# A change to a kernel

A Trainium2 kernel in raw Bass for eight cores. Each change is traced through the code before it is run; then its result is given, and at the end why.

## The inputs

From the reference program:

~~~python
kernel_name = 'mk_seq_postln_d1_jaxref_r4_d6ad85'
_drawn_inputs = setup_inputs
def setup_inputs(seed: int=0):
    np.random.seed(seed)
    _w = jnp.asarray
    def _L0_attn_setup():
        import jax, jax.numpy as jnp
        import numpy as np
        B, S, D = (8, 512, 256)
        key = jax.random.key(seed)
        kx, kw, kb = jax.random.split(key, 3)
        x = jax.random.normal(kx, (B, S, D), dtype=jnp.float32)
        W = jax.random.normal(kw, (3 * D, D), dtype=jnp.float32) * (1.0 / np.sqrt(D))
        b = jax.random.normal(kb, (3 * D,), dtype=jnp.float32) * 0.01
        return {'x': x, 'W': W, 'b': b}
    _L0_attn_in = _L0_attn_setup()
    def _L0_ffn_setup():
        import jax, jax.numpy as jnp
        import numpy as np
        EMB = 256
        FF = 4 * EMB
        def _ternary(w):
            scale = jnp.maximum(jnp.mean(jnp.abs(w)), 1e-08)
            w_t = jnp.clip(jnp.round(w / scale), -1.0, 1.0)
            return w + jax.lax.stop_gradient(w_t - w)
        key = jax.random.key(seed)
        kx, k1, k2, kb1, kb2 = jax.random.split(key, 5)
        x = jax.random.normal(kx, (4, 512, EMB), dtype=jnp.float32)
        lim1 = 1.0 / np.sqrt(EMB)
        lim2 = 1.0 / np.sqrt(FF)
        W1 = jax.random.uniform(k1, (FF, EMB), jnp.float32, -lim1, lim1)
        b1 = jax.random.uniform(kb1, (FF,), jnp.float32, -lim1, lim1)
        W2 = jax.random.uniform(k2, (EMB, FF), jnp.float32, -lim2, lim2)
        b2 = jax.random.uniform(kb2, (EMB,), jnp.float32, -lim2, lim2)
        return {'x': x, 'W1': W1, 'b1': b1, 'W2': W2, 'b2': b2}
    _L0_ffn_in = _L0_ffn_setup()
    _d = {'L0_attn_x': _L0_attn_in['x'], 'L0_attn_W': _L0_attn_in['W'], 'L0_attn_b': _L0_attn_in['b'], 'L0_ffn_W1': _L0_ffn_in['W1'], 'L0_ffn_b1': _L0_ffn_in['b1'], 'L0_ffn_W2': _L0_ffn_in['W2'], 'L0_ffn_b2': _L0_ffn_in['b2']}
    _x0 = _d['L0_attn_x']
    _d['L0_attn_x'] = jax.random.normal(jax.random.fold_in(jax.random.key(seed), 1), (8, 1024, 256), dtype=_x0.dtype)
    del _x0
    return _d
def setup_inputs(seed=0):
    import zlib
    import numpy as np
    out = dict(_drawn_inputs(seed))
    spreads = {}
    factors = {'L0_attn_b': 4.936, 'L0_ffn_b1': 23.028, 'L0_ffn_b2': 64.0}
    for name, (base, spread) in spreads.items():
        noise = np.random.default_rng([zlib.crc32(name.encode()), seed]).standard_normal(out[name].shape)
        drawn = base * np.exp(spread * noise) if base else spread * noise
        out[name] = jnp.asarray(drawn.astype(out[name].dtype))
    for name, factor in factors.items():
        out[name] = (out[name] * factor).astype(out[name].dtype)
    return out
~~~

## The kernel

This version passes the check below. Parts that the changes do not touch are left out, as marked.

~~~python
from contextlib import ExitStack
import concourse.bass as bass
from concourse import mybir
ALU = mybir.AluOpType
ACT = mybir.ActivationFunctionType
F32 = mybir.dt.float32
F32R = mybir.dt.float32r
AX_X = mybir.AxisListType.X
CORES = 8
P = 128
HALF = 512
LN_EPS = 1e-5
MIN_SCALE = 1e-8
W1, W2 = 0, 1
def postln_block_kernel(nc, x, x_t, w_qk, w_v, cols, rows, w1_t, w2_t, out):
    S, D = x.shape
    DC = D // P
    TILES = S // P
    NH = S // HALF
    TPH = HALF // P
    FF = w1_t.shape[2]
    FC = FF // P
    U = NH * FC
    DV = D + 2
    SCALE = 1.0 / D
    L = 2 * TILES
    assert D & (D - 1) == 0 and NH == 2 and DC == 2 and TILES == 8 and FC == 8
    PIECES = [(0, HALF // 2), (HALF // 2, HALF), (HALF, S)]
    def pieces_for(last_column):
        return len([a for a, _ in PIECES if a < last_column])
    with ExitStack() as ctx:
        def sb(name, shape, dt=F32):
            return ctx.enter_context(nc.sbuf_tensor(name, shape, dt))
        def sem(name):
            return ctx.enter_context(nc.semaphore(name))
        ones = sb("ones", [P, P])
        neg_half, eps, zero = sb("neg_half", [P, 1]), sb("eps", [P, 1]), sb("zero", [P, 1])
        gelu_of_zero = sb("gelu_of_zero", [P, 1])
        column = sb("column", [P, FC + P])
        b1_col, identity = column[:, 0:FC], column[:, FC:]
        b2_row = sb("b2_row", [P, D])
        bqk = sb("bqk", [P, DC])
        g_bias, v_bias = sb("g_bias", [P, DC]), sb("v_bias", [P, DV])
        m_hi, m_lo = sb("m_hi", [P, DC, D], F32R), sb("m_lo", [P, DC, D], F32R)
        wv_hi, wv_lo = sb("wv_hi", [P, DC, DV], F32R), sb("wv_lo", [P, DC, DV], F32R)
        w1 = sb("w1", [P, DC, FF], F32R)
        w2 = sb("w2", [P, FC, D], F32R)
        tern = [w1[:].rearrange("p a b -> p (a b)"), w2[:].rearrange("p a b -> p (a b)")]
        PARTS = 4
        PART = D * FF // P // PARTS
        abs_part, part_sum = sb("abs_part", [P, 2, PARTS]), sb("part_sum", [P, 2, 2])
        scale, cut = sb("scale", [P, 2]), sb("cut", [P, 2])
        CONSTS = 6
        xt_hi, xt_lo = sb("xt_hi", [P, DC, S], F32R), sb("xt_lo", [P, DC, S], F32R)
        g_hi, g_lo = sb("g_hi", [P, DC, S], F32R), sb("g_lo", [P, DC, S], F32R)
        v_scaled, v_hl = sb("v_scaled", [P, D]), sb("v_hl", [P, TILES, 2, D], F32R)
        p_f = sb("p_f", [P, 2, S])
        p_hi, p_lo = sb("p_hi", [P, TILES, S], F32R), sb("p_lo", [P, TILES, S], F32R)
        x1 = sb("x1", [P, TILES, D])
        s_max, s_bias = sb("s_max", [P, TILES]), sb("s_bias", [P, TILES])
        p_sum, p_rsum = sb("p_sum", [P, TILES]), sb("p_rsum", [P, TILES])
        stats, mean_var = sb("stats", [P, L, 6]), sb("mean_var", [P, L, 2])
        var_eps, neg_mean = sb("var_eps", [P, L]), sb("neg_mean", [P, L])
        rstd, shift = sb("rstd", [P, L]), sb("shift", [P, L])
        xt_raw = p_f[:].rearrange("p h (c n) -> p h c n", c=DC)
        h_f = p_f[:].rearrange("p a (c n) -> p (a c) n", n=HALF)
        RH = 4
        with ExitStack() as early:
            def sb_early(name, shape):
                return early.enter_context(nc.sbuf_tensor(name, shape, F32))
            abs_w = sb_early("abs_w", [P, 2, D * FF // P])
            wqk = sb_early("wqk", [P, DC, 2 * D + 2])
            wv_raw = sb_early("wv_raw", [P, DC, D])
            tern_raw = sb_early("tern_raw", [P, 2, D * FF // P])
            v_f = sb_early("v_f", [P, TILES, DV])
        wq, bq_bk, wk = wqk[:, :, 0:D], wqk[:, :, D:D + 2], wqk[:, :, D + 2:]
# ... lines 77 to 79 left out
        def second_half_in(p_part):
            return p_part[:].rearrange("p a (b n) -> p (a b) n", n=HALF)[:, 0:FC, :]
        h_hi, h_lo = [h0_hi[:], second_half_in(p_hi)], [h0_lo[:], second_half_in(p_lo)]
        psum = ctx.enter_context(nc.psum_tensor("psum", [P, 8, HALF], F32))
        SCORE_PAIRS = 3
        def ps_scores(j):
            return psum[:, 2 * (j % SCORE_PAIRS):2 * (j % SCORE_PAIRS) + 2, :]
        ps_m = psum[:, 0:DC, 0:D + 2]
        ps_bias = psum[:, 2, 0:2 * DC].rearrange("p (c z) -> p c z", z=2)
        ps_g = [psum[:, bank, :] for bank in (4, 5, 7, 6)]
        ps_v = [psum[:, bank, 0:DV] for bank in (6, 7, 2, 7, 6, 7, 6, 7)]
        ps_sums = psum[:, 6, 0:2]
        ACC = [7, 4, 6, 5, 7, 4, 6, 7, 4, 6, 7, 4, 6, 7, 4, 6]
        ps_acc = [psum[:, bank, :] for bank in ACC]
        def used_before(k):
            return max([n + 1 for n in range(k) if ACC[n] == ACC[k]])
        ps_t = psum[:, 2:2 + DC, :]
        UP = [0, 1, 5]
        ps_h = [psum[:, UP[u % len(UP)], :] for u in range(U)]
        wqk_loaded = [sem(f"wqk_loaded{f}") for f in range(DC)]
        wv_loaded, bv_loaded, b2_loaded, cols_loaded = sem("wv_loaded"), sem("bv_loaded"), sem("b2_loaded"), sem("cols_loaded")
        xt_loaded = [sem(f"xt_loaded{n}") for n in range(len(PIECES))]
        tern_loaded = [sem("w1_loaded"), sem("w2_loaded")]
        x_loaded = [sem(f"x_loaded{h}") for h in range(NH)]
        out_stored = sem("out_stored")
        const_set, bqk_set, dot_set = sem("const_set"), sem("bqk_set"), sem("dot_set")
        m_psum, bias_psum = sem("m_psum"), sem("bias_psum")
        m_hi_act, m_hi_dve, m_lo_set = sem("m_hi_act"), sem("m_hi_dve"), sem("m_lo_set")
        wv_hi_set, wv_lo_set, wb_hi_set, wb_lo_set, bias_set = sem("wv_hi_set"), sem("wv_lo_set"), sem("wb_hi_set"), sem("wb_lo_set"), sem("bias_set")
        sign_set, abs_set, abs_summed, abs_psum = sem("sign_set"), sem("abs_set"), sem("abs_summed"), sem("abs_psum")
        scale_set, cut_set, tern_set = sem("scale_set"), sem("cut_set"), sem("tern_set")
        xt_hi_set, xt_lo_set = sem("xt_hi_set"), sem("xt_lo_set")
        g_psum, g_hi_set, g_lo_set = sem("g_psum"), sem("g_hi_set"), sem("g_lo_set")
        v_psum, v_taken, v_scaled_set = sem("v_psum"), sem("v_taken"), sem("v_scaled_set")
# ... lines 114 to 121 left out
        b2_added = sem("b2_added")
# ... lines 123 to 127 left out
        def norms_by_act(count):
            return len([k for k in range(count) if k not in NORM_BY_DVE])
        def wait_normed(engine, count):
            engine.wait_ge(normed_act, norms_by_act(count))
            engine.wait_ge(normed_dve, count - norms_by_act(count))
        block = ctx.enter_context(nc.Block())
        @block.sync
        def _(sp):
            for f in range(DC):
                sp.dma_start(wqk[:, f, :], w_qk[:, f, :]).then_inc(wqk_loaded[f], 16)
            for n, (a, b) in enumerate(PIECES):
                half, first = a // HALF, a % HALF
                some = slice(first, first + b - a)
                sp.dma_start(xt_raw[:, half, :, some], x_t[half, :, :, some]).then_inc(xt_loaded[n], 16)
                if n == 1:
                    sp.dma_start(wv_raw[:], w_v).then_inc(wv_loaded, 16)
            sp.dma_start(v_bias[:, 0:D], rows[:, 0:D].broadcast_to([P, D])).then_inc(bv_loaded, 16)
            sp.dma_start(tern_raw[:, W1, :], w1_t.rearrange("p a b -> p (a b)")).then_inc(tern_loaded[W1], 16)
            sp.dma_start(tern_raw[:, W2, :], w2_t.rearrange("p a b -> p (a b)")).then_inc(tern_loaded[W2], 16)
            for h in range(NH):
                tiles = slice(h * TPH, (h + 1) * TPH)
                sp.dma_start(x1[:, tiles, :], x_view[:, tiles, :]).then_inc(x_loaded[h], 16)
            sp.dma_start(column[:], cols).then_inc(cols_loaded, 16)
            sp.dma_start(b2_row[:], rows[:, D:].broadcast_to([P, D])).then_inc(b2_loaded, 16)
            stores = 0
            for tiles in STORES:
                wait_normed(sp, TILES + tiles.stop)
                sp.dma_start(out_view[:, tiles, :], x1[:, tiles, :]).then_inc(out_stored, 16)
                stores += 1
            sp.wait_ge(out_stored, 16 * stores)
        @block.tensor
        def _(pe):
            def products(dst, terms, start=True, stop=True):
                for n, (lhs, rhs) in enumerate(terms):
                    last = nc.tensor.matmul(dst, lhs, rhs, start=start and n == 0,
                                            stop=stop and n == len(terms) - 1)
                return last
            def split_terms(l_hi, l_lo, r_hi, r_lo):
                return [(l_lo, r_hi), (l_hi, r_lo), (l_hi, r_hi)]
            def setup():
                pe.wait_ge(const_set, 1)
                for n in range(WARM_UP):
                    products(psum[:, 7, 0:P], [(ones[:], ones[:])])
                for f in range(DC):
                    pe.wait_ge(wqk_loaded[f], 16)
                    for c in range(DC):
                        last = nc.tensor.matmul(ps_m[:, c, :], wk[:, f, c * P:(c + 1) * P], wq_b[:, f, :],
                                                start=f == 0, stop=f == DC - 1)
                last.then_inc(m_psum, 1)
                for c in range(DC):
                    last = products(ps_bias[:, c, :], [(wq[:, f, c * P:(c + 1) * P], bq_bk[:, f, :])
                                                       for f in range(DC)])
                last.then_inc(bias_psum, 1)
            def values(j):
                rows_j = slice(j * P, (j + 1) * P)
                pe.wait_ge(xt_lo_set, pieces_for((j + 1) * P))
                if j == 0:
                    pe.wait_ge(wv_lo_set, 1)
                    pe.wait_ge(wb_lo_set, 1)
                elif j == 2:
                    pe.wait_ge(bias_set, 1)
                elif j == 3:
                    pe.wait_ge(v_taken, 2)
                elif j == TPH:
                    pe.wait_ge(scale_set, W1 + 1)
                elif j > TPH:
                    pe.wait_ge(g_lo_set, min(DC + j - TPH, NH * DC))
                    if j == TILES - 1:
                        pe.wait_ge(v_taken, j - 1)
                products(ps_v[j], [t for k in range(DC) for t in split_terms(
                    xt_hi[:, k, rows_j], xt_lo[:, k, rows_j], wv_hi[:, k, :], wv_lo[:, k, :])]).then_inc(v_psum, 1)
            def g_unit(u):
                half, c = u // DC, u % DC
                pe.wait_ge(xt_lo_set, pieces_for((half + 1) * HALF))
                if half:
                    pe.wait_ge(v_taken, TPH + c)
                columns = slice(half * HALF, (half + 1) * HALF)
                m_c = slice(c * P, (c + 1) * P)
                for k in range(DC):
                    if u == 0:
                        pe.wait_ge([m_hi_act, m_hi_dve][k], 1)
                    products(ps_g[u], [(m_hi[:, k, m_c], part[:, k, columns]) for part in (xt_lo, xt_hi)],
                             start=k == 0, stop=False)
                for k in range(DC):
                    if u == 0:
                        pe.wait_ge(m_lo_set, k + 1)
                    last = nc.tensor.matmul(ps_g[u], m_lo[:, k, m_c], xt_hi[:, k, columns], start=False,
                                            stop=k == DC - 1)
                last.then_inc(g_psum, 1)
            def scores(j):
                rows_j = slice(j * P, (j + 1) * P)
                if j % TPH == 0:
                    pe.wait_ge(g_lo_set, DC * (j // TPH + 1))
                if j == 0:
                    pe.wait_ge(xt_lo_set, len(PIECES))
                if j == 1:
                    pe.wait_ge(v_taken, 3)
                if j >= SCORE_PAIRS:
                    pe.wait_ge(exp_done, j - SCORE_PAIRS + 1)
                for half in range(NH):
                    columns = slice(half * HALF, (half + 1) * HALF)
                    last = products(ps_scores(j)[:, half, :], [t for k in range(DC) for t in split_terms(
                        g_hi[:, k, rows_j], g_lo[:, k, rows_j], xt_hi[:, k, columns], xt_lo[:, k, columns])])
                last.then_inc(s_psum, 1)
            def totals(n):
                if n == W1:
                    pe.wait_ge(bqk_set, 2)
                pe.wait_ge(abs_summed, n + 1)
                pe.wait_ge(v_taken, [1, 7][n])
                products(ps_sums, [(ones[:], part_sum[:, n, :])]).then_inc(abs_psum, 1)
            def mix_part(i, js):
                rows_i = slice(i * P, (i + 1) * P)
                if 0 in js:
                    if i == 0:
                        pe.wait_ge(v_taken, TILES)
                    elif i == 2:
                        pe.wait_ge(scale_set, W2 + 1)
# ... lines 245 to 262 left out
            def mix(i):
                mix_part(i, range(TILES))
            def first_mixes():
                for js in (range(TILES - 3), [TILES - 3], [TILES - 2], [TILES - 1]):
                    for i in range(FIRST):
                        mix_part(i, js)
            def transpose_half(half):
                wait_normed(pe, TPH * (half + 1))
                if half:
                    pe.wait_ge(t_lo_set, DC)
                else:
                    pe.wait_ge(cols_loaded, 16)
                    pe.wait_ge(exp_done, TILES)
                for c in range(DC):
                    for i in range(TPH):
                        last = nc.tensor.transpose(ps_t[:, c, i * P:(i + 1) * P],
                                                   x1[:, half * TPH + i, c * P:(c + 1) * P], identity[:])
                    last.then_inc(t_psum, 1)
            def up(u):
                half, f = u // FC, u % FC
                if f == 0:
                    pe.wait_ge(t_lo_set, DC * (half + 1))
                if u == 0:
                    pe.wait_ge(tern_set, 2 * PARTS)
                if u == 2:
                    pe.wait_ge(acc_free, 4)
                if u >= len(UP):
                    pe.wait_ge(gelu_done, u - len(UP) + 1)
                products(ps_h[u], [(w1[:, k, f * P:(f + 1) * P], part[:, half, k, :])
                                   for part in (x1t_lo, x1t_hi) for k in range(DC)]).then_inc(h_psum, 1)
            def down_part(t, fs):
# ... lines 294 to 303 left out
                if FC - 1 in fs:
                    last.then_inc(acc_psum, 1)
            def down(t):
                down_part(t, range(FC))
            def ups(units):
                for u in units:
                    up(u)
            setup()
            g_unit(0); g_unit(1)
            values(0); values(1); values(2)
            scores(0); values(3)
            totals(W1); scores(1)
            values(4); g_unit(2); scores(2)
            g_unit(3); values(5); scores(3)
# ... lines 318 to 335 left out
        def _(act):
            def xt_high(n):
                a, b = PIECES[n]
                act.wait_ge(xt_loaded[n], 16)
                nc.scalar.activation(xt_hi[:, :, a:b], xt_raw[:, a // HALF, :, a % HALF:a % HALF + b - a],
                                     ACT.Copy).then_inc(xt_hi_set, 1)
            def setup():
                xt_high(0)
                xt_high(1)
                act.wait_ge(wv_loaded, 16)
                nc.scalar.activation(wv_hi[:, :, 0:D], wv_raw[:], ACT.Copy).then_inc(wv_hi_set, 1)
                act.wait_ge(m_psum, 1)
                nc.scalar.activation(m_hi[:, 0, :], ps_m[:, 0, 0:D], ACT.Copy, scale=SCALE).then_inc(m_hi_act, 1)
                xt_high(2)
            def sign(n):
                act.wait_ge(tern_loaded[n], 16)
                nc.scalar.activation(tern[n], tern_raw[:, n, :], ACT.Sign).then_inc(sign_set, 1)
            def sums(n, parts):
                act.wait_ge(tern_loaded[n], 16)
                for k in parts:
                    some = slice(k * PART, (k + 1) * PART)
# ... lines 357 to 370 left out
            def p_high(j):
                act.wait_ge(exp_done, j + 1)
                nc.scalar.activation(p_hi[:, j, :], p_f[:, j % 2, :], ACT.Copy).then_inc(p_hi_set, 1)
            def v_high(j):
                act.wait_ge(rsum_set, j + 1)
                nc.scalar.activation(v_hl[:, j, 0, :], v_f[:, j, 0:D], ACT.Copy,
                                     scale=p_rsum[:, j:j + 1]).then_inc(v_hi_set, 1)
            def normalise(k):
                i = k % TILES
                act.wait_ge(shift_set, norms_by_act(k + 1))
                nc.scalar.activation(x1[:, i, :], x1[:, i, :], ACT.Identity, bias=shift[:, k:k + 1],
                                     scale=rstd[:, k:k + 1]).then_inc(normed_act, 1)
            def t_high(half):
                act.wait_ge(tern_set, 2 * PARTS)
                for c in range(DC):
                    act.wait_ge(t_psum, DC * half + c + 1)
                    nc.scalar.activation(x1t_hi[:, half, c, :], ps_t[:, c, :], ACT.Copy).then_inc(t_hi_set, 1)
# ... lines 388 to 395 left out
            def h_high(u):
                act.wait_ge(gelu_done, u + 1)
                act.wait_ge(acc_psum, TILES if u >= FC else 1)
                nc.scalar.activation(h_hi[u // FC][:, u % FC, :], h_f[:, u % RH, :], ACT.Copy).then_inc(h_hi_act, 1)
            def load_gelu():
                act.wait_ge(const_set, CONSTS)
                nc.scalar.activation(gelu_of_zero[:], zero[:], ACT.Gelu)
# ... lines 403 to 447 left out
        def _(dve):
            def xt_low(n):
                a, b = PIECES[n]
                dve.wait_ge(xt_hi_set, n + 1)
                nc.vector.tensor_tensor(xt_lo[:, :, a:b], xt_raw[:, a // HALF, :, a % HALF:a % HALF + b - a],
                                        xt_hi[:, :, a:b].bitcast(F32), ALU.subtract).then_inc(xt_lo_set, 1)
            def setup():
                nc.vector.memset(ones[:], 1.0).then_inc(const_set, 1)
                nc.vector.memset(neg_half[:], -0.5).then_inc(const_set, 1)
                nc.vector.memset(eps[:], LN_EPS).then_inc(const_set, 1)
                nc.vector.memset(zero[:], 0.0).then_inc(const_set, 1)
                nc.vector.memset(part_sum[:], 0.0).then_inc(const_set, 1)
                nc.vector.memset(v_bias[:, D:DV], 0.0).then_inc(const_set, 1)
                for f in range(DC):
                    dve.wait_ge(wqk_loaded[f], 16)
                nc.vector.tensor_tensor(bqk[:], bq_bk[:, :, 0], bq_bk[:, :, 1], ALU.mult).then_inc(bqk_set, 1)
                dve.wait_ge(const_set, CONSTS)
                dve.wait_ge(bqk_set, 1)
                nc.vector.tensor_reduce(part_sum[:, W1, 1:2], bqk[:], AX_X, ALU.add).then_inc(bqk_set, 1)
                xt_low(0)
                xt_low(1)
                dve.wait_ge(m_psum, 1)
                nc.vector.tensor_scalar(m_hi[:, 1, :], ps_m[:, 1, 0:D], SCALE, None, ALU.mult).then_inc(m_hi_dve, 1)
                dve.wait_ge(m_hi_act, 1)
                dve.wait_ge(m_hi_dve, 1)
                for k in range(DC):
                    nc.vector.scalar_tensor_tensor(m_lo[:, k, :], ps_m[:, k, 0:D], SCALE, m_hi[:, k, :].bitcast(F32),
                                                   ALU.mult, ALU.subtract).then_inc(m_lo_set, 1)
                nc.vector.tensor_scalar(wv_hi[:, :, D:DV], ps_m[:, :, D:D + 2], SCALE, None, ALU.mult).then_inc(wb_hi_set, 1)
                dve.wait_ge(wb_hi_set, 1)
                nc.vector.scalar_tensor_tensor(wv_lo[:, :, D:DV], ps_m[:, :, D:D + 2], SCALE,
                                               wv_hi[:, :, D:DV].bitcast(F32), ALU.mult, ALU.subtract).then_inc(wb_lo_set, 1)
                dve.wait_ge(bias_psum, 1)
                nc.vector.tensor_scalar(g_bias[:], ps_bias[:, :, 1], SCALE, None, ALU.mult).then_inc(bias_set, 1)
                dve.wait_ge(wv_hi_set, 1)
                nc.vector.tensor_tensor(wv_lo[:, :, 0:D], wv_raw[:], wv_hi[:, :, 0:D].bitcast(F32),
                                        ALU.subtract).then_inc(wv_lo_set, 1)
            def dot_bias():
                dve.wait_ge(abs_psum, W1 + 1)
                nc.vector.tensor_scalar(v_bias[:, D:D + 1], ps_sums[:, 1:2], SCALE, None, ALU.mult).then_inc(dot_set, 1)
                dve.wait_ge(dot_set, 1)
                dve.wait_ge(v_taken, 3)
                nc.vector.tensor_scalar(v_f[:, 0:3, D], v_f[:, 0:3, D], v_bias[:, D:D + 1], None,
                                        ALU.add).then_inc(dot_set, 1)
            def take_values(j):
                if j == 0:
                    dve.wait_ge(bv_loaded, 16)
                    dve.wait_ge(const_set, CONSTS)
                dve.wait_ge(v_psum, j + 1)
                nc.vector.tensor_tensor(v_f[:, j, :], ps_v[j], v_bias[:], ALU.add).then_inc(v_taken, 1)
            def g_low(u):
                half, c = u // DC, u % DC
                columns = slice(half * HALF, (half + 1) * HALF)
                dve.wait_ge(g_hi_set, u + 1)
                nc.vector.scalar_tensor_tensor(g_lo[:, c, columns], ps_g[u], g_bias[:, c:c + 1],
                                               g_hi[:, c, columns].bitcast(F32), ALU.add, ALU.subtract).then_inc(g_lo_set, 1)
            def abs_sums(n):
                dve.wait_ge(abs_set, PARTS * (n + 1))
                nc.vector.tensor_reduce(part_sum[:, n, 0:1], abs_part[:, n, :], AX_X, ALU.add).then_inc(abs_summed, 1)
            def thresholds(n):
                dve.wait_ge(abs_psum, n + 1)
                nc.vector.tensor_scalar(scale[:, n:n + 1], ps_sums[:, 0:1], 1.0 / (D * FF), MIN_SCALE,
                                        ALU.mult, ALU.max).then_inc(scale_set, 1)
                dve.wait_ge(scale_set, n + 1)
                nc.vector.tensor_scalar(cut[:, n:n + 1], scale[:, n:n + 1], 0.5, None, ALU.mult).then_inc(cut_set, 1)
            def ternary(n, part):
                dve.wait_ge(cut_set, n + 1)
                dve.wait_ge(sign_set, n + 1)
                some = slice(part * PART, (part + 1) * PART)
                nc.vector.scalar_tensor_tensor(tern[n][:, some], abs_w[:, n, some], cut[:, n:n + 1],
                                               tern[n][:, some].bitcast(F32), ALU.is_gt, ALU.mult).then_inc(tern_set, 1)
            def row_max(j):
                dve.wait_ge(s_psum, j + 1)
                nc.vector.tensor_reduce(s_max[:, j:j + 1], ps_scores(j).rearrange("p a n -> p (a n)"),
                                        AX_X, ALU.max, negate=True).then_inc(max_set, 1)
            def exp_bias(j):
                t = v_f[:, j, D:D + 1]
                if j == 0:
                    dve.wait_ge(dot_set, 2)
                dve.wait_ge(v_taken, j + 1)
                dve.wait_ge(max_set, j + 1)
                nc.vector.scalar_tensor_tensor(s_bias[:, j:j + 1], s_max[:, j:j + 1], t, t,
                                               ALU.subtract, ALU.add).then_inc(bias_ready, 1)
            def softmax_sums(j):
                dve.wait_ge(exp_done, j + 1)
                nc.vector.reciprocal(p_rsum[:, j:j + 1], p_sum[:, j:j + 1]).then_inc(rsum_set, 1)
            def p_low(j):
                dve.wait_ge(p_hi_set, j + 1)
                nc.vector.tensor_tensor(p_lo[:, j, :], p_f[:, j % 2, :], p_hi[:, j, :].bitcast(F32),
                                        ALU.subtract).then_inc(p_lo_set, 1)
            def add_low(k):
                i = k % TILES
# ... lines 540 to 551 left out
            def norm_stats(k):
                dve.wait_ge(acc_free, k + 1)
                nc.vector.bn_stats(stats[:, k, :], x1[:, k % TILES, :]).then_inc(stats_set, 1)
            def mean_variance(k):
                dve.wait_ge(stats_set, k + 1)
                nc.vector.bn_aggr(mean_var[:, k, :], stats[:, k, :]).then_inc(mv_set, 1)
# ... lines 558 to 572 left out
            def h_high(u):
                dve.wait_ge(gelu_done, u + 1)
                dve.wait_ge(acc_psum, TILES if u >= FC else 1)
                nc.vector.tensor_copy(h_hi[u // FC][:, u % FC, :], h_f[:, u % RH, :]).then_inc(h_hi_dve, 1)
            def h_low(u):
                if u in H_HIGH_ACT:
                    dve.wait_ge(h_hi_act, len([n for n in H_HIGH_ACT if n <= u]))
                else:
                    dve.wait_ge(h_hi_dve, len([n for n in range(u + 1) if n not in H_HIGH_ACT]))
                nc.vector.tensor_tensor(h_lo[u // FC][:, u % FC, :], h_f[:, u % RH, :],
                                        h_hi[u // FC][:, u % FC, :].bitcast(F32), ALU.subtract).then_inc(h_lo_set, 1)
            def h_halves(units):
                for n, u in enumerate(units):
# ... lines 586 to 588 left out
                        h_low(u - 1)
                h_low(units[-1])
            setup()
            xt_low(2)
            g_low(0)
            g_low(1)
            take_values(0)
            take_values(1)
            take_values(2)
            abs_sums(W1)
            for j in range(TILES):
                row_max(j)
                if j:
                    softmax_sums(j - 1)
                else:
                    dot_bias()
                exp_bias(j)
                if j == 0:
                    take_values(3)
                    thresholds(W1)
                    ternary(W1, 0)
                if j == 5:
# ... lines 611 to 660 left out
        def _(pool):
            def v_low(j):
                pool.wait_ge(rsum_set, j + 1)
                if j:
                    pool.wait_ge(v_lo_set, j)
                nc.gpsimd.tensor_tensor(v_scaled[:], v_f[:, j, 0:D], p_rsum[:, j:j + 1].broadcast_to([P, D]),
                                        ALU.mult).then_inc(v_scaled_set, 1)
                pool.wait_ge(v_hi_set, j + 1)
                pool.wait_ge(v_scaled_set, j + 1)
                nc.gpsimd.tensor_tensor(v_hl[:, j, 1, :], v_scaled[:], v_hl[:, j, 0, :].bitcast(F32),
                                        ALU.subtract).then_inc(v_lo_set, 1)
            def norm_factors(k):
                with_shift = k not in NORM_BY_DVE
                pool.wait_ge(mv_set, k + 1)
                nc.gpsimd.tensor_tensor(var_eps[:, k:k + 1], mean_var[:, k, 1:2], eps[:], ALU.add).then_inc(eps_set, 1)
                if with_shift:
                    nc.gpsimd.tensor_tensor(neg_mean[:, k:k + 1], zero[:], mean_var[:, k, 0:1], ALU.subtract)
                pool.wait_ge(eps_set, k + 1)
                nc.gpsimd.tensor_tensor(rstd[:, k:k + 1], var_eps[:, k:k + 1], neg_half[:], ALU.pow).then_inc(rstd_set, 1)
                if with_shift:
                    pool.wait_ge(rstd_set, k + 1)
                    nc.gpsimd.tensor_tensor(shift[:, k:k + 1], neg_mean[:, k:k + 1], rstd[:, k:k + 1],
                                            ALU.mult).then_inc(shift_set, 1)
            def add_b2(half):
                pool.wait_ge(t_psum, DC * (half + 1))
                if half == 0:
                    pool.wait_ge(b2_loaded, 16)
                for i in range(half * TPH, (half + 1) * TPH):
                    nc.gpsimd.tensor_tensor(x1[:, i, :], x1[:, i, :], b2_row[:], ALU.add).then_inc(b2_added, 1)
            pool.wait_ge(const_set, CONSTS)
            for j in range(TILES):
                v_low(j)
            for k in range(6):
                norm_factors(k)
            add_b2(0)
            for k in range(6, 8):
                norm_factors(k)
            add_b2(1)
            for k in range(8, L):
                norm_factors(k)
WARM_UP = 5
FIRST = 3
H_HIGH_ACT = [3, 5, 6, 7, 9, 11, 13, 15]
NORM_BY_DVE = [3, 7, 12, 13, 14, 15]
STORES = [slice(a, b) for a, b in ((0, 2), (2, 4), (4, 6), (6, 7), (7, 8))]
_INS = ["x", "x_t", "w_qk", "w_v", "cols", "rows", "w1_t", "w2_t"]
def kernel(L0_attn_x, L0_attn_W, L0_attn_b, L0_ffn_W1, L0_ffn_b1, L0_ffn_W2, L0_ffn_b2):
    import numpy as np
    import concourse.bacc as bacc
    from concourse import mybir as _mybir
    from concourse.bass_utils import run_bass_kernel_spmd as run
    x, W, b, W1_, b1, W2_, b2 = (np.asarray(a) for a in (
        L0_attn_x, L0_attn_W, L0_attn_b, L0_ffn_W1, L0_ffn_b1, L0_ffn_W2, L0_ffn_b2))
    B, S, D = x.shape
    FF = W1_.shape[0]
    DC, FC, TILES, NH = D // P, FF // P, S // P, S // HALF
    assert B == CORES
    def chunks(a, n):
        return a.reshape(n, P, -1).transpose(1, 0, 2)
    shared = {
        "w_qk": chunks(np.concatenate([W[:D], b[:D, None], b[D:2 * D, None], W[D:2 * D]], axis=1), DC),
        "w_v": chunks(W[2 * D:].T, DC),
        "cols": np.concatenate([b1.reshape(FC, P).T, np.eye(P, dtype=x.dtype)], axis=1),
        "rows": np.concatenate([b[2 * D:], b2]).reshape(1, 2 * D),
        "w1_t": chunks(W1_.T, DC),
        "w2_t": chunks(W2_.T, FC),
    }
    x_t = x.reshape(B, P, NH, TILES // NH, DC, P).transpose(0, 2, 5, 4, 3, 1).reshape(B, NH, P, DC, HALF)
    shared = {n: np.ascontiguousarray(a) for n, a in shared.items()}
    in_maps = [{f"in_{n}": a for n, a in {
        **shared, "x": np.ascontiguousarray(x[c]), "x_t": np.ascontiguousarray(x_t[c])}.items()} for c in range(CORES)]
    nc = bacc.Bacc("TRN2", target_bir_lowering=False, num_devices=CORES)
    args = [nc.dram_tensor(f"in_{n}", in_maps[0][f"in_{n}"].shape, _mybir.dt.from_np(in_maps[0][f"in_{n}"].dtype),
                           kind="ExternalInput").ap() for n in _INS]
    out = nc.dram_tensor("out_0", (S, D), _mybir.dt.from_np(x.dtype), kind="ExternalOutput").ap()
    postln_block_kernel(nc, *args, out)
    r = run(nc, in_maps, core_ids=list(range(CORES)))
    return np.stack([r.results[c]["out_0"] for c in range(CORES)])
~~~

## The check

Each version is built for the chip and then run in the instruction-level simulator with its race detector on. The run must end, and the outputs must be finite and agree with the reference within bounds. A version can fail by a data race, a semaphore race, a deadlock, NaN or inf, wrong values, a read of memory that it has not written, or a refusal by the build. The simulator fills memory that was never written with NaN and refuses most reads of bytes that still belong to an earlier tile.

## Change 1, to the kernel above

~~~diff
--- before.py
+++ after.py
@@ -12,7 +12,7 @@
 LN_EPS = 1e-5
 MIN_SCALE = 1e-8
 W1, W2 = 0, 1
-def postln_block_kernel(nc, x, x_t, w_qk, w_v, cols, rows, w1_t, w2_t, out):
+def postln_block_kernel(nc, x, x_t, w_qk, w_v, cols, w1_t, w2_t, out):
     S, D = x.shape
     DC = D // P
     TILES = S // P
@@ -25,7 +25,6 @@
     SCALE = 1.0 / D
     L = 2 * TILES
     assert D & (D - 1) == 0 and NH == 2 and DC == 2 and TILES == 8 and FC == 8
-    PIECES = [(0, HALF // 2), (HALF // 2, HALF), (HALF, S)]
     def pieces_for(last_column):
         return len([a for a, _ in PIECES if a < last_column])
     with ExitStack() as ctx:
@@ -36,11 +35,12 @@
         ones = sb("ones", [P, P])
         neg_half, eps, zero = sb("neg_half", [P, 1]), sb("eps", [P, 1]), sb("zero", [P, 1])
         gelu_of_zero = sb("gelu_of_zero", [P, 1])
-        column = sb("column", [P, FC + P])
-        b1_col, identity = column[:, 0:FC], column[:, FC:]
-        b2_row = sb("b2_row", [P, D])
+        column = sb("column", [P, FC + P + D])
+        b1_col, identity, b2_row = column[:, 0:FC], column[:, FC:FC + P], column[:, FC + P:]
+        wv_in = sb("wv_in", [P, DC * D + DV])
+        wv_raw, v_bias = wv_in[:, 0:DC * D].rearrange("p (c d) -> p c d", c=DC), wv_in[:, DC * D:]
         bqk = sb("bqk", [P, DC])
-        g_bias, v_bias = sb("g_bias", [P, DC]), sb("v_bias", [P, DV])
+        g_bias = sb("g_bias", [P, DC])
         m_hi, m_lo = sb("m_hi", [P, DC, D], F32R), sb("m_lo", [P, DC, D], F32R)
         wv_hi, wv_lo = sb("wv_hi", [P, DC, DV], F32R), sb("wv_lo", [P, DC, DV], F32R)
         w1 = sb("w1", [P, DC, FF], F32R)
@@ -49,8 +49,9 @@
         PARTS = 4
         PART = D * FF // P // PARTS
         abs_part, part_sum = sb("abs_part", [P, 2, PARTS]), sb("part_sum", [P, 2, 2])
+        dot_sum = sb("dot_sum", [P, 2])
         scale, cut = sb("scale", [P, 2]), sb("cut", [P, 2])
-        CONSTS = 6
+        CONSTS = 7
         xt_hi, xt_lo = sb("xt_hi", [P, DC, S], F32R), sb("xt_lo", [P, DC, S], F32R)
         g_hi, g_lo = sb("g_hi", [P, DC, S], F32R), sb("g_lo", [P, DC, S], F32R)
         v_scaled, v_hl = sb("v_scaled", [P, D]), sb("v_hl", [P, TILES, 2, D], F32R)
@@ -62,7 +63,9 @@
         stats, mean_var = sb("stats", [P, L, 6]), sb("mean_var", [P, L, 2])
         var_eps, neg_mean = sb("var_eps", [P, L]), sb("neg_mean", [P, L])
         rstd, shift = sb("rstd", [P, L]), sb("shift", [P, L])
-        xt_raw = p_f[:].rearrange("p h (c n) -> p h c n", c=DC)
+        def xt_raw(n):
+            a, b = PIECES[n]
+            return p_f[:].rearrange("p h n -> p (h n)")[:, DC * a:DC * b].rearrange("p (c n) -> p c n", c=DC)
         h_f = p_f[:].rearrange("p a (c n) -> p (a c) n", n=HALF)
         RH = 4
         with ExitStack() as early:
@@ -70,7 +73,6 @@
                 return early.enter_context(nc.sbuf_tensor(name, shape, F32))
             abs_w = sb_early("abs_w", [P, 2, D * FF // P])
             wqk = sb_early("wqk", [P, DC, 2 * D + 2])
-            wv_raw = sb_early("wv_raw", [P, DC, D])
             tern_raw = sb_early("tern_raw", [P, 2, D * FF // P])
             v_f = sb_early("v_f", [P, TILES, DV])
         wq, bq_bk, wk = wqk[:, :, 0:D], wqk[:, :, D:D + 2], wqk[:, :, D + 2:]
@@ -87,7 +89,8 @@
         ps_m = psum[:, 0:DC, 0:D + 2]
         ps_bias = psum[:, 2, 0:2 * DC].rearrange("p (c z) -> p c z", z=2)
         ps_g = [psum[:, bank, :] for bank in (4, 5, 7, 6)]
-        ps_v = [psum[:, bank, 0:DV] for bank in (6, 7, 2, 7, 6, 7, 6, 7)]
+        ps_dot = psum[:, 2, 2 * DC:2 * DC + 2]
+        ps_v = [psum[:, bank, 0:DV] for bank in (6, 7, 3, 2, 6, 7, 6, 7)]
         ps_sums = psum[:, 6, 0:2]
         ACC = [7, 4, 6, 5, 7, 4, 6, 7, 4, 6, 7, 4, 6, 7, 4, 6]
         ps_acc = [psum[:, bank, :] for bank in ACC]
@@ -97,14 +100,14 @@
         UP = [0, 1, 5]
         ps_h = [psum[:, UP[u % len(UP)], :] for u in range(U)]
         wqk_loaded = [sem(f"wqk_loaded{f}") for f in range(DC)]
-        wv_loaded, bv_loaded, b2_loaded, cols_loaded = sem("wv_loaded"), sem("bv_loaded"), sem("b2_loaded"), sem("cols_loaded")
+        wv_loaded, cols_loaded = sem("wv_loaded"), sem("cols_loaded")
         xt_loaded = [sem(f"xt_loaded{n}") for n in range(len(PIECES))]
         tern_loaded = [sem("w1_loaded"), sem("w2_loaded")]
         x_loaded = [sem(f"x_loaded{h}") for h in range(NH)]
         out_stored = sem("out_stored")
         const_set, bqk_set, dot_set = sem("const_set"), sem("bqk_set"), sem("dot_set")
-        m_psum, bias_psum = sem("m_psum"), sem("bias_psum")
-        m_hi_act, m_hi_dve, m_lo_set = sem("m_hi_act"), sem("m_hi_dve"), sem("m_lo_set")
+        m_psum, bias_psum, dot_psum = sem("m_psum"), sem("bias_psum"), sem("dot_psum")
+        m_hi_set, m_lo_set = sem("m_hi_set"), sem("m_lo_set")
         wv_hi_set, wv_lo_set, wb_hi_set, wb_lo_set, bias_set = sem("wv_hi_set"), sem("wv_lo_set"), sem("wb_hi_set"), sem("wb_lo_set"), sem("bias_set")
         sign_set, abs_set, abs_summed, abs_psum = sem("sign_set"), sem("abs_set"), sem("abs_summed"), sem("abs_psum")
         scale_set, cut_set, tern_set = sem("scale_set"), sem("cut_set"), sem("tern_set")
@@ -133,22 +136,22 @@
         block = ctx.enter_context(nc.Block())
         @block.sync
         def _(sp):
+            def load_piece(n):
+                a, b = PIECES[n]
+                piece = x_t[P * DC * a:P * DC * b].rearrange("(p c n) -> p c n", p=P, c=DC)
+                sp.dma_start(xt_raw(n), piece).then_inc(xt_loaded[n], 16)
             for f in range(DC):
-                sp.dma_start(wqk[:, f, :], w_qk[:, f, :]).then_inc(wqk_loaded[f], 16)
-            for n, (a, b) in enumerate(PIECES):
-                half, first = a // HALF, a % HALF
-                some = slice(first, first + b - a)
-                sp.dma_start(xt_raw[:, half, :, some], x_t[half, :, :, some]).then_inc(xt_loaded[n], 16)
-                if n == 1:
-                    sp.dma_start(wv_raw[:], w_v).then_inc(wv_loaded, 16)
-            sp.dma_start(v_bias[:, 0:D], rows[:, 0:D].broadcast_to([P, D])).then_inc(bv_loaded, 16)
+                sp.dma_start(wqk[:, f, :], w_qk[f, :, :]).then_inc(wqk_loaded[f], 16)
+            load_piece(0)
+            sp.dma_start(wv_in[:, 0:DC * D + D], w_v).then_inc(wv_loaded, 16)
+            load_piece(1)
+            load_piece(2)
             sp.dma_start(tern_raw[:, W1, :], w1_t.rearrange("p a b -> p (a b)")).then_inc(tern_loaded[W1], 16)
             sp.dma_start(tern_raw[:, W2, :], w2_t.rearrange("p a b -> p (a b)")).then_inc(tern_loaded[W2], 16)
             for h in range(NH):
                 tiles = slice(h * TPH, (h + 1) * TPH)
                 sp.dma_start(x1[:, tiles, :], x_view[:, tiles, :]).then_inc(x_loaded[h], 16)
             sp.dma_start(column[:], cols).then_inc(cols_loaded, 16)
-            sp.dma_start(b2_row[:], rows[:, D:].broadcast_to([P, D])).then_inc(b2_loaded, 16)
             stores = 0
             for tiles in STORES:
                 wait_normed(sp, TILES + tiles.stop)
@@ -178,16 +181,17 @@
                     last = products(ps_bias[:, c, :], [(wq[:, f, c * P:(c + 1) * P], bq_bk[:, f, :])
                                                        for f in range(DC)])
                 last.then_inc(bias_psum, 1)
+                pe.wait_ge(bqk_set, 2)
+                products(ps_dot, [(ones[:], dot_sum[:])]).then_inc(dot_psum, 1)
             def values(j):
                 rows_j = slice(j * P, (j + 1) * P)
                 pe.wait_ge(xt_lo_set, pieces_for((j + 1) * P))
                 if j == 0:
                     pe.wait_ge(wv_lo_set, 1)
                     pe.wait_ge(wb_lo_set, 1)
-                elif j == 2:
+                elif j == 3:
                     pe.wait_ge(bias_set, 1)
-                elif j == 3:
-                    pe.wait_ge(v_taken, 2)
+                    pe.wait_ge(dot_set, 1)
                 elif j == TPH:
                     pe.wait_ge(scale_set, W1 + 1)
                 elif j > TPH:
@@ -205,7 +209,7 @@
                 m_c = slice(c * P, (c + 1) * P)
                 for k in range(DC):
                     if u == 0:
-                        pe.wait_ge([m_hi_act, m_hi_dve][k], 1)
+                        pe.wait_ge(m_hi_set, k + 1)
                     products(ps_g[u], [(m_hi[:, k, m_c], part[:, k, columns]) for part in (xt_lo, xt_hi)],
                              start=k == 0, stop=False)
                 for k in range(DC):
@@ -221,7 +225,7 @@
                 if j == 0:
                     pe.wait_ge(xt_lo_set, len(PIECES))
                 if j == 1:
-                    pe.wait_ge(v_taken, 3)
+                    pe.wait_ge(v_taken, 4)
                 if j >= SCORE_PAIRS:
                     pe.wait_ge(exp_done, j - SCORE_PAIRS + 1)
                 for half in range(NH):
@@ -230,8 +234,6 @@
                         g_hi[:, k, rows_j], g_lo[:, k, rows_j], xt_hi[:, k, columns], xt_lo[:, k, columns])])
                 last.then_inc(s_psum, 1)
             def totals(n):
-                if n == W1:
-                    pe.wait_ge(bqk_set, 2)
                 pe.wait_ge(abs_summed, n + 1)
                 pe.wait_ge(v_taken, [1, 7][n])
                 products(ps_sums, [(ones[:], part_sum[:, n, :])]).then_inc(abs_psum, 1)
@@ -276,7 +278,7 @@
                 for c in range(DC):
                     for i in range(TPH):
                         last = nc.tensor.transpose(ps_t[:, c, i * P:(i + 1) * P],
-                                                   x1[:, half * TPH + i, c * P:(c + 1) * P], identity[:])
+                                                   x1[:, half * TPH + i, c * P:(c + 1) * P], identity)
                     last.then_inc(t_psum, 1)
             def up(u):
                 half, f = u // FC, u % FC
@@ -309,9 +311,10 @@
                 for u in units:
                     up(u)
             setup()
+            values(0); values(1)
             g_unit(0); g_unit(1)
-            values(0); values(1); values(2)
-            scores(0); values(3)
+            values(2); values(3)
+            scores(0)
             totals(W1); scores(1)
             values(4); g_unit(2); scores(2)
             g_unit(3); values(5); scores(3)
@@ -337,15 +340,15 @@
             def xt_high(n):
                 a, b = PIECES[n]
                 act.wait_ge(xt_loaded[n], 16)
-                nc.scalar.activation(xt_hi[:, :, a:b], xt_raw[:, a // HALF, :, a % HALF:a % HALF + b - a],
-                                     ACT.Copy).then_inc(xt_hi_set, 1)
+                nc.scalar.activation(xt_hi[:, :, a:b], xt_raw(n), ACT.Copy).then_inc(xt_hi_set, 1)
             def setup():
                 xt_high(0)
+                act.wait_ge(wv_loaded, 16)
+                nc.scalar.activation(wv_hi[:, :, 0:D], wv_raw, ACT.Copy).then_inc(wv_hi_set, 1)
                 xt_high(1)
-                act.wait_ge(wv_loaded, 16)
-                nc.scalar.activation(wv_hi[:, :, 0:D], wv_raw[:], ACT.Copy).then_inc(wv_hi_set, 1)
-                act.wait_ge(m_psum, 1)
-                nc.scalar.activation(m_hi[:, 0, :], ps_m[:, 0, 0:D], ACT.Copy, scale=SCALE).then_inc(m_hi_act, 1)
+                act.wait_ge(wb_lo_set, 1)
+                for k in range(DC):
+                    nc.scalar.activation(m_hi[:, k, :], ps_m[:, k, 0:D], ACT.Copy, scale=SCALE).then_inc(m_hi_set, 1)
                 xt_high(2)
             def sign(n):
                 act.wait_ge(tern_loaded[n], 16)
@@ -449,7 +452,7 @@
             def xt_low(n):
                 a, b = PIECES[n]
                 dve.wait_ge(xt_hi_set, n + 1)
-                nc.vector.tensor_tensor(xt_lo[:, :, a:b], xt_raw[:, a // HALF, :, a % HALF:a % HALF + b - a],
+                nc.vector.tensor_tensor(xt_lo[:, :, a:b], xt_raw(n),
                                         xt_hi[:, :, a:b].bitcast(F32), ALU.subtract).then_inc(xt_lo_set, 1)
             def setup():
                 nc.vector.memset(ones[:], 1.0).then_inc(const_set, 1)
@@ -457,44 +460,39 @@
                 nc.vector.memset(eps[:], LN_EPS).then_inc(const_set, 1)
                 nc.vector.memset(zero[:], 0.0).then_inc(const_set, 1)
                 nc.vector.memset(part_sum[:], 0.0).then_inc(const_set, 1)
-                nc.vector.memset(v_bias[:, D:DV], 0.0).then_inc(const_set, 1)
+                nc.vector.memset(dot_sum[:], 0.0).then_inc(const_set, 1)
+                nc.vector.memset(v_bias[:, D + 1:DV], 0.0).then_inc(const_set, 1)
                 for f in range(DC):
                     dve.wait_ge(wqk_loaded[f], 16)
                 nc.vector.tensor_tensor(bqk[:], bq_bk[:, :, 0], bq_bk[:, :, 1], ALU.mult).then_inc(bqk_set, 1)
                 dve.wait_ge(const_set, CONSTS)
                 dve.wait_ge(bqk_set, 1)
-                nc.vector.tensor_reduce(part_sum[:, W1, 1:2], bqk[:], AX_X, ALU.add).then_inc(bqk_set, 1)
+                nc.vector.tensor_reduce(dot_sum[:, 0:1], bqk[:], AX_X, ALU.add).then_inc(bqk_set, 1)
                 xt_low(0)
-                xt_low(1)
+                dve.wait_ge(wv_hi_set, 1)
+                nc.vector.tensor_tensor(wv_lo[:, :, 0:D], wv_raw, wv_hi[:, :, 0:D].bitcast(F32),
+                                        ALU.subtract).then_inc(wv_lo_set, 1)
                 dve.wait_ge(m_psum, 1)
-                nc.vector.tensor_scalar(m_hi[:, 1, :], ps_m[:, 1, 0:D], SCALE, None, ALU.mult).then_inc(m_hi_dve, 1)
-                dve.wait_ge(m_hi_act, 1)
-                dve.wait_ge(m_hi_dve, 1)
-                for k in range(DC):
-                    nc.vector.scalar_tensor_tensor(m_lo[:, k, :], ps_m[:, k, 0:D], SCALE, m_hi[:, k, :].bitcast(F32),
-                                                   ALU.mult, ALU.subtract).then_inc(m_lo_set, 1)
                 nc.vector.tensor_scalar(wv_hi[:, :, D:DV], ps_m[:, :, D:D + 2], SCALE, None, ALU.mult).then_inc(wb_hi_set, 1)
                 dve.wait_ge(wb_hi_set, 1)
                 nc.vector.scalar_tensor_tensor(wv_lo[:, :, D:DV], ps_m[:, :, D:D + 2], SCALE,
                                                wv_hi[:, :, D:DV].bitcast(F32), ALU.mult, ALU.subtract).then_inc(wb_lo_set, 1)
+                xt_low(1)
+                for k in range(DC):
+                    dve.wait_ge(m_hi_set, k + 1)
+                    nc.vector.scalar_tensor_tensor(m_lo[:, k, :], ps_m[:, k, 0:D], SCALE, m_hi[:, k, :].bitcast(F32),
+                                                   ALU.mult, ALU.subtract).then_inc(m_lo_set, 1)
                 dve.wait_ge(bias_psum, 1)
                 nc.vector.tensor_scalar(g_bias[:], ps_bias[:, :, 1], SCALE, None, ALU.mult).then_inc(bias_set, 1)
-                dve.wait_ge(wv_hi_set, 1)
-                nc.vector.tensor_tensor(wv_lo[:, :, 0:D], wv_raw[:], wv_hi[:, :, 0:D].bitcast(F32),
-                                        ALU.subtract).then_inc(wv_lo_set, 1)
-            def dot_bias():
-                dve.wait_ge(abs_psum, W1 + 1)
-                nc.vector.tensor_scalar(v_bias[:, D:D + 1], ps_sums[:, 1:2], SCALE, None, ALU.mult).then_inc(dot_set, 1)
-                dve.wait_ge(dot_set, 1)
-                dve.wait_ge(v_taken, 3)
-                nc.vector.tensor_scalar(v_f[:, 0:3, D], v_f[:, 0:3, D], v_bias[:, D:D + 1], None,
-                                        ALU.add).then_inc(dot_set, 1)
+                dve.wait_ge(dot_psum, 1)
+                nc.vector.tensor_scalar(v_bias[:, D:D + 1], ps_dot[:, 0:1], SCALE, None, ALU.mult).then_inc(dot_set, 1)
             def take_values(j):
                 if j == 0:
-                    dve.wait_ge(bv_loaded, 16)
+                    dve.wait_ge(wv_loaded, 16)
                     dve.wait_ge(const_set, CONSTS)
+                    dve.wait_ge(dot_set, 1)
                 dve.wait_ge(v_psum, j + 1)
-                nc.vector.tensor_tensor(v_f[:, j, :], ps_v[j], v_bias[:], ALU.add).then_inc(v_taken, 1)
+                nc.vector.tensor_tensor(v_f[:, j, :], ps_v[j], v_bias, ALU.add).then_inc(v_taken, 1)
             def g_low(u):
                 half, c = u // DC, u % DC
                 columns = slice(half * HALF, (half + 1) * HALF)
@@ -522,8 +520,6 @@
                                         AX_X, ALU.max, negate=True).then_inc(max_set, 1)
             def exp_bias(j):
                 t = v_f[:, j, D:D + 1]
-                if j == 0:
-                    dve.wait_ge(dot_set, 2)
                 dve.wait_ge(v_taken, j + 1)
                 dve.wait_ge(max_set, j + 1)
                 nc.vector.scalar_tensor_tensor(s_bias[:, j:j + 1], s_max[:, j:j + 1], t, t,
@@ -589,22 +585,20 @@
                         h_low(u - 1)
                 h_low(units[-1])
             setup()
+            take_values(0)
+            take_values(1)
             xt_low(2)
             g_low(0)
             g_low(1)
-            take_values(0)
-            take_values(1)
             take_values(2)
+            take_values(3)
             abs_sums(W1)
             for j in range(TILES):
                 row_max(j)
                 if j:
                     softmax_sums(j - 1)
-                else:
-                    dot_bias()
                 exp_bias(j)
                 if j == 0:
-                    take_values(3)
                     thresholds(W1)
                     ternary(W1, 0)
                 if j == 5:
@@ -684,9 +678,9 @@
             def add_b2(half):
                 pool.wait_ge(t_psum, DC * (half + 1))
                 if half == 0:
-                    pool.wait_ge(b2_loaded, 16)
+                    pool.wait_ge(cols_loaded, 16)
                 for i in range(half * TPH, (half + 1) * TPH):
-                    nc.gpsimd.tensor_tensor(x1[:, i, :], x1[:, i, :], b2_row[:], ALU.add).then_inc(b2_added, 1)
+                    nc.gpsimd.tensor_tensor(x1[:, i, :], x1[:, i, :], b2_row, ALU.add).then_inc(b2_added, 1)
             pool.wait_ge(const_set, CONSTS)
             for j in range(TILES):
                 v_low(j)
@@ -698,12 +692,13 @@
             add_b2(1)
             for k in range(8, L):
                 norm_factors(k)
-WARM_UP = 5
+WARM_UP = 6
 FIRST = 3
 H_HIGH_ACT = [3, 5, 6, 7, 9, 11, 13, 15]
 NORM_BY_DVE = [3, 7, 12, 13, 14, 15]
 STORES = [slice(a, b) for a, b in ((0, 2), (2, 4), (4, 6), (6, 7), (7, 8))]
-_INS = ["x", "x_t", "w_qk", "w_v", "cols", "rows", "w1_t", "w2_t"]
+PIECES = [(0, 256), (256, 512), (512, 1024)]
+_INS = ["x", "x_t", "w_qk", "w_v", "cols", "w1_t", "w2_t"]
 def kernel(L0_attn_x, L0_attn_W, L0_attn_b, L0_ffn_W1, L0_ffn_b1, L0_ffn_W2, L0_ffn_b2):
     import numpy as np
     import concourse.bacc as bacc
@@ -718,14 +713,14 @@
     def chunks(a, n):
         return a.reshape(n, P, -1).transpose(1, 0, 2)
     shared = {
-        "w_qk": chunks(np.concatenate([W[:D], b[:D, None], b[D:2 * D, None], W[D:2 * D]], axis=1), DC),
-        "w_v": chunks(W[2 * D:].T, DC),
-        "cols": np.concatenate([b1.reshape(FC, P).T, np.eye(P, dtype=x.dtype)], axis=1),
-        "rows": np.concatenate([b[2 * D:], b2]).reshape(1, 2 * D),
+        "w_qk": np.concatenate([W[:D], b[:D, None], b[D:2 * D, None], W[D:2 * D]], axis=1).reshape(DC, P, -1),
+        "w_v": np.concatenate([chunks(W[2 * D:].T, DC).reshape(P, -1), np.broadcast_to(b[2 * D:], (P, D))], axis=1),
+        "cols": np.concatenate([b1.reshape(FC, P).T, np.eye(P, dtype=x.dtype), np.broadcast_to(b2, (P, D))], axis=1),
         "w1_t": chunks(W1_.T, DC),
         "w2_t": chunks(W2_.T, FC),
     }
-    x_t = x.reshape(B, P, NH, TILES // NH, DC, P).transpose(0, 2, 5, 4, 3, 1).reshape(B, NH, P, DC, HALF)
+    x_t = x.reshape(B, P, TILES, DC, P).transpose(0, 4, 3, 2, 1).reshape(B, P, DC, S)
+    x_t = np.concatenate([x_t[:, :, :, first:last].reshape(B, -1) for first, last in PIECES], axis=1)
     shared = {n: np.ascontiguousarray(a) for n, a in shared.items()}
     in_maps = [{f"in_{n}": a for n, a in {
         **shared, "x": np.ascontiguousarray(x[c]), "x_t": np.ascontiguousarray(x_t[c])}.items()} for c in range(CORES)]
~~~

### Trace

1. Hunks in order.
   - Signature: `rows` dropped; `PIECES` moves to module level.
   - `column` grows to `[P, FC + P + D]` and holds `b2_row`. `wv_in` holds `wv_raw` and `v_bias`. `dot_sum` is new. `CONSTS` is 7.
   - `xt_raw(n)` views `p_f` piece by piece. `wv_raw` leaves the early stack.
   - `ps_dot` is bank 2, columns 4:6. `ps_v` banks become (6, 7, 3, 2, 6, 7, 6, 7).
   - Semaphores: `bv_loaded` and `b2_loaded` go, `dot_psum` comes, and `m_hi_set` replaces two.
   - SP: new source layouts and load order.
   - PE: dot product in `setup`; waits change in `values`, `g_unit`, `scores` and `totals`; call order changes.
   - ACT: `wv_hi` earlier, both `m_hi` chunks after `wb_lo_set`.
   - DVE: `setup` reordered, `dot_bias` removed, `take_values` moved.
   - Pool: waits `cols_loaded`. Host: arrays repacked, `WARM_UP` is 6.

2. Layouts. `w_qk` is (2, 128, 1026/2+1) with rows of D+1+1+D = 514, so `w_qk[f, :, :]` is [128, 514] and matches `wqk[:, f, :]`. `w_v` is 512 + 256 = 768 columns, matching `wv_in[:, 0:DC * D + D]`. `cols` is 8 + 128 + 256 = 392, matching `column`. (The fraction above is wrong: the row is simply 514.)

3. `x_t`. The transpose gives (B, feature, DC, tile, row), so column = tile·128 + row, as the old half-wise order gave. Piece 0 takes 128·2·256 = 65536 elements at offset 0, piece 1 starts at 65536, and piece 2 starts at 131072 with length 131072. The device slices `P * DC * a : P * DC * b` give the same bounds. In `p_f` the pieces occupy columns 0:512, 512:1024 and 1024:2048, disjoint. They must be consumed before the exponentials overwrite `p_f`: `scores(0)` waits `xt_lo_set` 3, and exponentials depend on scores.

4. `v_bias` columns. The DMA writes wv_in 0:768, that is v_bias 0:256. The memset writes `v_bias[:, D + 1:DV]`, column 257. Column 256 is written from `ps_dot`. No overlap. `take_values(0)` waits `wv_loaded` 16, `const_set` 7 and `dot_set` 1, covering all three. The memsets are ones, neg_half, eps, zero, part_sum, dot_sum and v_bias: 7, equal to `CONSTS`.

5. `dot_sum`. The memset precedes `dve.wait_ge(const_set, CONSTS)`, and then the reduce writes column 0 and makes `bqk_set` 2. PE waits 2, so both columns are ready. `totals(W1)` loses that wait, but part_sum column 1 is now only the memset, and `abs_summed` comes from DVE after its constants wait. Values: all eight takes now add the dot, whereas before it was three by patch and five directly. The sums agree.

6. Deadlock at the start? PE: M, bias, then dot after `bqk_set` 2, which needs only wqk and constants. DVE: xt_low(0), wv_lo after ACT's wv_hi, wb_hi and wb_lo after `m_psum`, xt_low(1), then m_lo after `m_hi_set`. ACT: xt_high(0), wv_hi, xt_high(1), then waits `wb_lo_set`, which DVE reaches without m_hi. PE values(0), values(1) need xt_lo 1 (`pieces_for(256)` is 1). g_unit(0) needs 2 pieces and m_hi/m_lo. No cycle appears. DVE then takes 0 and 1, does xt_low(2) and g_low(0..1), and takes 2 and 3; PE issues values(2), values(3) before scores(0), whose g_lo and xt_lo arrive earlier on DVE.

7. Banks of moved values. values(2) uses bank 3, not used before. values(3) uses bank 2 after `bias_set` and `dot_set`, so both small reads are done. scores(1) uses banks 2 and 3 after `v_taken` 4: both taken. values(4) uses bank 6 after `scale_set` 1, following the totals read. g_unit(2) uses bank 7 after `v_taken` 4. values(7) reuses bank 7 after `v_taken` 6. All closed by the quoted waits.

8. Banks 0 and 1, ACT against DVE. DVE reads both in the wb operations. ACT reads only after `wb_lo_set` 1. DVE reads chunk k after `m_hi_set` k+1, while ACT may be on chunk 1 and DVE on chunk 0, in different banks. `scores(0)` follows `g_lo_set` 2, which follows m_lo on DVE. Clean, and even two reads of a bank are kept apart.

9. Bank 2, PE against DVE. PE: bias matmuls into `psum[:, 2, 0:4]`, `.then_inc(bias_psum, 1)`, `pe.wait_ge(bqk_set, 2)`, then `products(ps_dot, ...)` writes `psum[:, 2, 4:6]` on all 128 partitions. DVE: `dve.wait_ge(bias_psum, 1)`, then reads `ps_bias[:, :, 1]` in bank 2; only afterwards `dve.wait_ge(dot_psum, 1)`. Does anything order the dot write and the bias read? `bqk_set` 2 is incremented by DVE long before the read, so it does not put the write after the read. To put the write before the read, DVE must have observed `dot_psum` or a later PE increment. Its earlier waits are `wqk_loaded`, `const_set`, `bqk_set`, `xt_hi_set`, `wv_hi_set`, `m_psum`, `wb_hi_set`, `m_hi_set` and `bias_psum`. ACT's chain to `m_hi_set` carries only `wb_lo_set`, `wv_loaded` and `xt_loaded`. None carries the dot. The pair is unordered, on the same bank and all quadrants. The bytes are disjoint, but the Trainium skill's PSUM page says a TensorE write and a VectorE read of one bank × quadrant collide even at disjoint columns, and that waits must guard the bank, not the address. In likely timing the dot finishes well before DVE arrives, since DVE has several wide operations first, but no wait guarantees it.

10. Does the dot's start flag harm the bias sums? It clears written-bits in bank 2 only, and the bias groups are finished. Values stay intact.

11. Space. Persistent tensors: 512 + 16 + 1568 + 3080 + 16 + 4096 + 4128 + 16384 + 72 + 16384 + 16384 + 1024 + 16384 + 8192 + 65536 + 8192 + 896 = 162864 bytes. The early set is 16384 + 4112 + 16384 + 8256 = 45136. The late set over it is in left-out lines; the uses of `x1t_hi`, `x1t_lo`, `h0_hi` and `h0_lo` imply 8192·2 + 16384·2 = 49152, giving 212016 against about 208 KiB. It fits narrowly, with some hundreds of bytes for padding.

12. Overlay shift. Removing 2048 early bytes moves tern_raw and v_f under the late buffers. `t_high` waits `tern_set` 8 and `h_high` waits `acc_psum`; both come after the raw weights and v_f have been consumed. `t_low` is left out. The printed waits cover the shifted overlap.

13. Pool. `b2_row` now rides on `cols`, and Pool waits `cols_loaded` 16 before `add_b2(0)`; `identity` as a slice keeps its shape [128, 128]. `m_hi_set` increments come from ACT alone, in its FIFO order, so waits 1 and 2 have one meaning.

14. Weighing. Values, layouts, counts and start order come out right. The one fault is step 9: the `ps_dot` write and the `ps_bias` read share bank 2 with no ordering. It should be reported as a bank conflict if the detector judges by ordering at bank level; if it compares only bytes or actual times, the version would pass. The forecast is a data race, with real doubt.

Verdict before the run: it fails with a data race (chance of passing: 42 in 100).

### Result

The version failed with a data race.

~~~text
PsumBankConflict: PSUM bank conflict (core 0): DVE READ(psum) and the earlier PE WRITE(psum) both use PSUM bank 2, partitions 0-31, and nothing orders them: the earlier instruction is PE instruction #15 and engine DVE is only synchronized with PE instructions through #14.
Prior Instruction I-99 :  PE Matmult wait:S[bqk_set]>=2 out=[dt.float32@psum_set+1028:[[4096, 128], [1, 2]]] in=[dt.float32@dot_sum_set:[[2, 128], [1, 2]], dt.float32@ones_set:[[128, 128], [1, 128]]] start_tensor_calc=True stop_tensor_calc=True tile_size=(128, 128) tile_position=(0, 0)  update:S[dot_psum]++1
Current Instruction I-945 : DVE TensorScalarPtr wait:S[bias_psum]>=1 out=[dt.float32@g_bias_set:[[2, 128], [1, 2]]] in=[dt.float32@psum_set+1025:[[4096, 128], [2, 2]], 0.00390625] op0=AluOpType.mult reverse0=False op1=AluOpType.bypass reverse1=False apply_transpose=False is_tensor_scalar_addr=False is_scalar_tensor_tensor=False is_tensor_tensor_scan=False negate_second_output=False  update:S[bias_set]++1
~~~

## Trying a fix

Step 9 found this: PE #15 is the `ps_dot` matmul at psum offset 1028, and the DVE read at 1025 is `ps_bias`, synchronized only through #14 by `bias_psum`. DVE must wait for `dot_psum` before its first read of bank 2.

~~~diff
--- before.py
+++ after.py
@@ -484,6 +484,6 @@
                                                    ALU.mult, ALU.subtract).then_inc(m_lo_set, 1)
                 dve.wait_ge(bias_psum, 1)
+                dve.wait_ge(dot_psum, 1)
                 nc.vector.tensor_scalar(g_bias[:], ps_bias[:, :, 1], SCALE, None, ALU.mult).then_inc(bias_set, 1)
-                dve.wait_ge(dot_psum, 1)
                 nc.vector.tensor_scalar(v_bias[:, D:D + 1], ps_dot[:, 0:1], SCALE, None, ALU.mult).then_inc(dot_set, 1)
             def take_values(j):
~~~

Both DVE reads of bank 2 now follow PE's dot matmul, and `values(3)` still waits for both reads. PE's dot needs only `bqk_set` 2, which DVE supplies earlier in `setup`, so the moved wait closes no cycle. No count or space total changes. The other printed bank handovers are guarded; the remaining risk is a second fault in the left-out lines, such as the shifted overlay. Chance of passing: 90 in 100.

The patched version passed the check.

The run confirms the repair: with the `dot_psum` wait first, no fault shows. The patch cures the conflict and keeps the whole change. It gives up only the overlap of the `g_bias` read with the dot product. The forecast's remark on the shifted overlay rested on left-out lines; the check reported no fault there. The patched version was not run on a chip.

## Why change 1 failed

The deciding rule stands in the Trainium skill's PSUM page: accesses by two engines are kept apart per bank × quadrant, not per address. A semaphore that counts the earlier product says nothing of the later one.

The first kernel had no second small product in bank 2. Its next writer there, `values(2)`, waited for `bias_set`.

By that page a chip would be harmed if the two accesses overlapped: wrong reads and an error status. That overlap is not run.

The trace in hindsight. The forecast was right. Step 9 decided it: it went through DVE's earlier waits without finding one that covers the dot. One remark is false: the parenthesis in step 2 calls its fraction wrong, but 1026/2+1 is 513+1 = 514, the row length the step needs, so its conclusion stands. The sums in step 11 (162864, 45136, 212016), the piece offsets of step 3 and the seven constants of step 4 hold on a recount.

The first result settles the doubt in step 14: the detector judges by ordering at bank level, not by bytes or by actual times. The patched version's pass agrees with steps 6, 11 and 13 on start order, space and the Pool wait. Step 11's late buffers and step 12's `t_low` rested on left-out lines. Step 9's remark that the dot likely finishes early is a guess, not measured. The trace named no second fault, and the patched version showed none.

To carry over. When a matmul result is moved into a PSUM bank that already holds another result in the same 32-partition quadrants, check that every read or write of the earlier result by another engine is ordered with the new write, even when the columns are disjoint. A wait on the earlier product's semaphore does not cover the later product.
